# A change to a kernel

A Trainium2 kernel in raw Bass. Each change is traced through the code before it is run; then its result is given, and at the end why.

## The inputs

From the reference program:

~~~python
kernel_name = 'mk_sandwich_d2_jaxref_r4_96a8b0'
~~~

The reference program's inputs, by name, type and shape:

~~~text
L0_attn_x: float32 [2, 2048, 256]
L0_attn_w_attn: float32 [768, 256]
L0_attn_w_proj: float32 [256, 256]
L0_ffn_gate_w: float32 [8, 256]
L0_ffn_w1: float32 [8, 256, 704]
L0_ffn_w2: float32 [8, 704, 256]
L0_ffn_w3: float32 [8, 256, 704]
L0_ffn_sw1: float32 [256, 384]
L0_ffn_sw2: float32 [384, 256]
L0_ffn_sw3: float32 [256, 384]
L1_attn_Wq: float32 [256, 256]
L1_attn_Wk: float32 [256, 256]
L1_attn_Wv: float32 [256, 256]
L1_attn_Wo: float32 [256, 256]
L1_attn_G1: float32 [256, 16]
L1_attn_G2: float32 [16, 256]
L1_attn_gamma: float32 [256]
L1_attn_beta: float32 [256]
L1_attn_theta: float32 [16, 1, 16]
L1_ffn_wf: float32 [256, 256]
L1_ffn_uf: float32 [256, 256]
L1_ffn_bf: float32 [256]
L1_ffn_wi: float32 [256, 256]
L1_ffn_ui: float32 [256, 256]
L1_ffn_bi: float32 [256]
L1_ffn_wc: float32 [256, 256]
L1_ffn_uc: float32 [256, 256]
L1_ffn_bc: float32 [256]
L1_ffn_wo: float32 [256, 256]
L1_ffn_uo: float32 [256, 256]
L1_ffn_bo: float32 [256]
L1_ffn_in_c: float32 [256]
~~~

## The kernel

This version passes the check below. Parts that the changes do not touch are left out, as marked.

~~~python
from contextlib import ExitStack, contextmanager
import numpy as np
import concourse.bass as bass
from concourse import mybir
P = 128
F32 = mybir.dt.float32
F16 = mybir.dt.float16
I32 = mybir.dt.int32
ALU = mybir.AluOpType
ACT = mybir.ActivationFunctionType
AX_X = mybir.AxisListType.X
LANES = (0, 1)
LN_EPS = 1e-5
HEADS, WIN = 16, 64
LATE = 12
@contextmanager
def memory(nc, phase):
    with ExitStack() as stack:
        def sb(name, shape, dt=F32):
            return stack.enter_context(nc.sbuf_tensor(f"{phase}_{name}", list(shape), dt))
        def ps(name, shape):
            return stack.enter_context(nc.psum_tensor(f"{phase}_{name}", list(shape), F32))
        yield sb, ps
def bc(ap, dim, n):
    return ap.unsqueeze(dim).broadcast_to([*ap.shape[:dim], n, *ap.shape[dim:]])
def chunks(ap, k):
    return ap.rearrange("p (k n) -> p k n", k=k)
def kcn(a):
    return a.rearrange("(k p) n -> p k n", p=P)
def semaphores(nc, phase, names):
    return {n: nc.alloc_semaphore(f"{phase}_{n}") for n in names.split()}
def finish(nc, S):
    nc.clear_and_free_semaphores([*S.values()])
    nc.all_engine_barrier()
def tile(step, lag, n):
    return (step - lag,) if 0 <= step - lag < n else ()
def rows(dr, i):
    return dr[i * P:(i + 1) * P, :]
class LayerNorm:
    def __init__(self, sb, name):
        self.st, self.mv = sb(f"{name}_st", [P, 6]), sb(f"{name}_mv", [P, 2])
        self.ve, self.rstd = sb(f"{name}_ve", [P, 1]), sb(f"{name}_rs", [P, 1])
def ln_stats(e, S, tag, i, ln, src):
    e.bn_stats(ln.st[:], src).then_inc(S[f"st{tag}"], 1)
    e.wait_ge(S[f"st{tag}"], i + 1)
    e.bn_aggr(ln.mv[:], ln.st[:]).then_inc(S[f"mv{tag}"], 1)
def ln_rstd(e, S, tag, i, ln, half):
    e.wait_ge(S[f"mv{tag}"], i + 1)
    e.tensor_scalar(ln.ve[:], ln.mv[:, 1:2], LN_EPS, None, ALU.add).then_inc(S[f"ve{tag}"], 1)
    e.wait_ge(S[f"ve{tag}"], i + 1)
    if i >= 2:
        e.wait_ge(S[f"ln{tag}"], i - 1)
    e.tensor_tensor(ln.rstd[:], ln.ve[:], half, ALU.pow).then_inc(S[f"rs{tag}"], 1)
def ln_apply(e, S, tag, i, ln, src, out):
    e.wait_ge(S[f"rs{tag}"], i + 1)
    e.tensor_scalar(out, src, ln.mv[:, 0:1], ln.rstd[:, 0:1], ALU.subtract, ALU.mult).then_inc(S[f"ln{tag}"], 1)
def const_layout(T=4096, C=256, heads=16, experts=8, slots=71):
    p, nt = np.arange(P), T // P
    e, t = np.divmod(np.arange(experts * nt), nt)
    return {
# ... lines 61 to 65 left out
        "rank": np.tile(experts - np.arange(experts), (P, 1)),
        "goes_on": np.tile(t > 0, (P, 1)),
        "one_e": np.ones((P, experts)),
        "slot": np.tile(np.arange(slots), (P, 1)),
        "token": p[:, None] + P * np.arange(nt)[None, :] - T // 2,
        "causal": p[:, None] <= p[None, :],
        "row": np.tile(p, (P, 1)),
    }
class Loads:
    def __init__(self, nc, name, pairs):
        self.pairs, self.sem = pairs, nc.alloc_semaphore(name)
    def start(self, e):
        for dst, src in self.pairs:
            e.dma_start(dst, src).then_inc(self.sem, 16)
    def wait(self, e):
        e.wait_ge(self.sem, 16 * len(self.pairs))
def build(nc, A, dram):
    T, C = A["x"].shape
    KC = C // P
    NT = T // P
    E, F = A["w13"].shape[0] // (2 * C), A["w13"].shape[1]
    KF = -(-F // P)
    SLOTS = (2 * T + E * (P - 1)) // P
# ... lines 89 to 92 left out
    with ExitStack() as keep:
        def sb(name, shape, dt=F32):
            return keep.enter_context(nc.sbuf_tensor(name, list(shape), dt))
# ... lines 96 to 111 left out
        with ExitStack() as moe:
            w13 = moe.enter_context(nc.sbuf_tensor("w13", [P, E, KC, 2 * F], F32))
            assert E * KC == pieces and E * KF % pieces == 0
            def w13_piece(t):
                n, dst = F // P * P, w13[:, t // KC, t % KC, :]
                first, second = (rows(A["w13"], t + (t // KC + part) * KC) for part in range(2))
                return (dst[:, 0:F], first), (dst[:, F:2 * F - n], second[:, n:F]), (dst[:, 2 * F - n:2 * F], second[:, 0:n])
            def w2_piece(w2, t):
                n = E * KF // pieces
                return (w2[:, t * n:(t + 1) * n, :],
                        A["w2"][t * n * P:(t + 1) * n * P, :].rearrange("(k p) n -> p k n", p=P))
            lane_w = moe.enter_context(nc.sbuf_tensor("lane_w", [P, 2, KC, 2 * F], F32))
# ... lines 124 to 132 left out
def local_and_route(nc, A, keep, Sw, x1, xn1, xn1T, ysh, logits, weight, place, source, expert, K, T, C, KC, NT, E, SLOTS,
                    first, others, shared, later, w13_piece, w2_piece):
    assert T <= 4096
    D = C // HEADS
    NB = HEADS // 2
    HC = 64 // D
    RX, RO = 8, 4
    F = A["sw1"].shape[1]
    KF = F // P
    R = 2 * P
    HALF = (T // 2 - LATE // 2 * P) // R
    NG = 2 * HALF
    PIECES = NT // 2
    Q = 4
    G = 2 * NT // Q
    ident, gate = K["ident"], Sw["gateT"]
    outs = " ".join(f"out{r}" for r in range(RO))
    S = semaphores(nc, "wa", f"xa0 xa1 {outs} xno0 xno1 xts0 xts1 w13 set vb_set mv1 rs1 ap1 xnTp xnT k q v k1 km kmg"
                             " qT vb S mx sub exp pTp pTa pTb pv rec yn yTp yT z st2 mv2 ve2 rs2 ln2 xo mv3 rs3 ap3"
                             " x1p x1T lgp lg")
    V = semaphores(nc, "sr", "xt0 xt1 xt2 ha hb hc ga gb gT y yo yst0 yst1 w2"
                             " v e0 e1 x0 x1 pt zero eq hot token rows mm src idx")
    lead = [nc.alloc_semaphore(f"lead{L}") for L in LANES]
    with memory(nc, "wa") as (sb, ps):
# ... lines 157 to 160 left out
        XA = [sb(f"xa{r}", [P, C]) for r in range(RX)]
        XO = [sb(f"xo{r}", [P, C]) for r in range(RO)]
        B = [{} for L in LANES]
# ... lines 164 to 173 left out
    w2 = keep.enter_context(nc.sbuf_tensor("w2", [P, E * (A["w2"].shape[0] // E // P), C], F32))
    slots = [{"xa": keep.enter_context(nc.sbuf_tensor(f"slot_xa{L}", [P, C], F32)),
              "idx": keep.enter_context(nc.sbuf_tensor(f"slot_idx{L}", [P, 1], I32))} for L in LANES]
    bA, bB, bC, bR, pfx, ptot, psrc = bqv, bxk, bS[:, 0], bS[:, 1], bP[:, 0], bP[:, 1], bY
    with memory(nc, "sr") as (sb, ps):
        sw1, sw3, sw2 = (Sw[n] for n in ("sw1", "sw3", "sw2"))
        XT = [Sw[f"xt{r}"] for r in range(3)]
        GT, YO = ([Sw[f"{n}{L}"] for L in LANES] for n in ("g", "yo"))
# ... lines 182 to 195 left out
        Y = bY[:, 0:HEADS * (D + 1)]
        Y3 = Y.rearrange("p (h d) -> p h d", h=HEADS)
        STEPS = NT + 8
        EARLY = 2
        FIRST_HOT = 5
        def hot_groups(q):
            n = (q - FIRST_HOT) * 4
            return (range(n, n + 2), range(n + 2, n + 4)) if 0 <= n < G else ((), ())
        def row0(g):
            return g // HALF * (T // 2) + g % HALF * R
        def pair_at(b):
            return b // 2 % 2 * 4 + b // 4 * 2 + b % 2
        def load_tokens(e, g):
            if g >= 3:
                e.wait_ge(V["hc"], g - 2)
            for L in LANES:
                e.wait_ge(S[f"xts{L}"], 16 * (row0(g) // R + 1))
            e.dma_start(XT[g % 3][:], kcn(xn1T)[:, :, row0(g):row0(g) + R]).then_inc(V[f"xt{g % 3}"], 16)
        def store_shared(e, g):
            e.wait_ge(V["yo"], g + 1)
            e.dma_start(ysh[row0(g):row0(g) + R, :].rearrange("(q p) c -> p q c", p=P),
                        YO[g % 2][:]).then_inc(V[f"yst{g % 2}"], 16)
# ... lines 218 to 264 left out
        def up(e, w, f, g, out):
            for k in range(KC):
                o = e.matmul(out, w[:, k, f * P:(f + 1) * P], XT[g % 3][:, k, :], start=(k == 0), stop=(k == KC - 1))
            return o
# ... lines 269 to 289 left out
        def result(e, g):
            e.wait_ge(V["gT"], g + 1)
            if g >= 1:
                e.wait_ge(V["yo"], g)
            for q in range(2):
                for f in range(KF):
                    o = e.matmul(bR[:, q * C:(q + 1) * C], GT[g % 2][:, f, q * P:(q + 1) * P], sw2[:, f, :],
                                 start=(f == 0), stop=(f == KF - 1))
            o.then_inc(V["y"], 1)
        def sources(e, n):
            d = hot[n % 2]
            e.wait_ge(V["hot"], n + 1)
            e.wait_ge(V["rows"], n + 1)
            for q in range(Q):
                o = e.matmul(psrc[:, 0:SLOTS], d["r"][:, q], d["s"][:, q], start=False, stop=False,
                             skip_group_check=True)
            o.then_inc(V["mm"], 1)
        def tensor(e):
            first.wait(e)
            for s in range(STEPS):
# ... lines 310 to 360 left out
                for i in tile(s, 8, NT):
# ... lines 362 to 367 left out
                    for k in range(KC):
                        o = e.matmul(bP[:, 1, 0:E], B[i % 2]["x1T"][:, k, :], gate[:, k, 0:E], start=(k == 0),
                                     stop=(k == KC - 1))
                    o.then_inc(S["lgp"], 1)
# ... lines 372 to 435 left out
        def vector(e):
            n = 0
            def then(o):
                nonlocal n
                n += 1
                o.then_inc(V["v"], 1)
                e.wait_ge(V["v"], n)
            def one_hot(src, m, out):
                then(e.tensor_reduce(m[:], src[:], AX_X, ALU.max))
                then(e.tensor_tensor(eq[:], src[:], bc(m[:], 2, E), ALU.is_equal))
                then(e.tensor_tensor(eq[:], eq[:], bc(K["rank"], 1, NT), ALU.mult))
                then(e.tensor_reduce(top[:], eq[:], AX_X, ALU.max))
                then(e.tensor_tensor(out[:], eq[:], bc(top[:], 2, E), ALU.is_equal))
            def choose():
                one_hot(logits, m1, pick[0])
                then(e.scalar_tensor_tensor(rest[:], pick[0][:], -3.0e38, logits[:], ALU.mult, ALU.add))
                one_hot(rest, m2, pick[1])
            def weigh():
                e.tensor_tensor(ex[:], logits[:], bc(m1[:], 2, E), ALU.subtract).then_inc(V["x0"], 1)
                e.wait_ge(V["e0"], 1)
                then(e.tensor_reduce(rs[:], ex[:], AX_X, ALU.add))
                then(e.reciprocal(weight[:, 0, :], rs[:]))
                e.tensor_tensor(dm[:], m2[:], m1[:], ALU.subtract).then_inc(V["x1"], 1)
                e.wait_ge(V["e1"], 1)
                then(e.tensor_tensor(weight[:, 1, :], dm[:], weight[:, 0, :], ALU.mult))
                then(e.tensor_tensor(mask[:], pick[0][:].rearrange("p t e -> p e t"),
                                     pick[1][:].rearrange("p t e -> p e t"), ALU.add))
# ... lines 463 to 476 left out
            def places():
                for k in range(2):
                    then(e.tensor_tensor(eq[:], pick[k][:], pos[:].rearrange("p e t -> p t e"), ALU.mult))
                    then(e.tensor_reduce(top[:], eq[:], AX_X, ALU.add))
                    then(e.tensor_copy(place[:, k, :], top[:]))
                    then(e.tensor_scalar(pi[:], place[:, k, :], P - 1, None, ALU.bitwise_and))
                    then(e.tensor_copy(row[:, k, :], pi[:]))
                    then(e.tensor_scalar(pi[:], place[:, k, :], 7, None, ALU.logical_shift_right))
                    then(e.tensor_copy(slot[:, k, :], pi[:]))
            def owners():
                then(e.tensor_tensor(cmp[:], bc(cum[:], 1, SLOTS), bc(K["slot"], 2, E), ALU.is_le))
                then(e.tensor_reduce(se[:], cmp[:], AX_X, ALU.add))
                then(e.tensor_scalar(expert[:], se[:], float(E - 1), None, ALU.min))
                then(e.tensor_copy(token[:], K["token"][:, 0:Q]))
                e.memset(hot[0]["r"][:], 0.0).then_inc(V["zero"], 1)
            def gated(g):
                e.wait_ge(V["ga"], g + 1)
                e.wait_ge(V["gb"], g + 1)
                e.wait_ge(V["hc"], g + 1)
                gt = GT[g % 2]
                e.tensor_tensor(gt[:, 2], gt[:, 2], bB[:, R:2 * R], ALU.mult)
                e.tensor_tensor(gt[:, 0:2], gt[:, 0:2], chunks(bC[:], 2), ALU.mult).then_inc(V["gT"], 1)
            def one_hot_groups(groups):
                for m in groups:
# ... lines 501 to 512 left out
            for s in range(STEPS):
# ... lines 514 to 561 left out
                for i in tile(s, 1, NT):
                    e.wait_ge(S[f"xa{i % 2}"], 16 * (i // 2 + 1))
                    norm_stats(e, S, "1", i, B[i % 2]["ln1"], XA[i % RX][:], 3)
                for i in tile(s, 6, NT):
                    e.wait_ge(S["xo"], i + 1)
                    norm_stats(e, S, "3", i, B[i % 2]["ln3"], XO[i % RO][:], 3)
                if s == NT + 3:
                    gated(0)
# ... lines 570 to 590 left out
        def scalar(e):
            def silu(g):
                e.wait_ge(V["ha"], g + 1)
                if g >= 2:
                    e.wait_ge(V["y"], g - 1)
                e.activation(GT[g % 2][:, 0:2], chunks(bA[:], 2), ACT.Silu).then_inc(V["ga"], 1)
                e.wait_ge(V["hb"], g + 1)
                e.activation(GT[g % 2][:, 2], bB[:, 0:R], ACT.Silu).then_inc(V["gb"], 1)
            def shared_rows(g):
                e.wait_ge(V["y"], g + 1)
                if g >= 2:
                    e.wait_ge(V[f"yst{g % 2}"], 16 * (g // 2))
                e.copy(YO[g % 2][:], chunks(bR[:], 2)).then_inc(V["yo"], 1)
# ... lines 604 to 607 left out
            for s in range(STEPS):
                for i in tile(s, 2, NT):
                    d = B[i % 2]
                    if i >= 2:
                        e.wait_ge(S["xnTp"], i - 1)
                    norm_apply(e, S, "1", i, d["ln1"], XA[i % RX][:], d["xn"][:])
                    e.wait_ge(S["xnTp"], i + 1)
                    if i >= 2:
# ... lines 616 to 677 left out
        def gpsimd(e):
            e.memset(B[1]["vb"][:], 0.0).then_inc(S["set"], 1)
            first.wait(e)
            for s in range(STEPS):
# ... lines 682 to 696 left out
                for i in tile(s, 1, NT):
                    norm_scale(e, S, "1", i, B[i % 2]["ln1"], K["half"], 3)
                for i in tile(s, 6, NT):
                    norm_scale(e, S, "3", i, B[i % 2]["ln3"], K["half"], 3)
# ... lines 701 to 727 left out
def shared_space(W, space, A, C, KC):
    KF, EW, R = A["sw1"].shape[1] // P, A["gateT"].shape[1], 2 * P
    at = 0
    for name, k, n in (("gateT", KC, EW), ("xt0", KC, R), ("xt1", KC, R), ("xt2", KC, R), ("g0", KF, R), ("g1", KF, R),
                       ("yo0", 2, C), ("yo1", 2, C)):
        W[name] = space[:, at:at + k * n].rearrange("p (k n) -> p k n", k=k)
        at += k * n
TWO_PI = 2 * np.pi
TURN_HI = 6.28125
TURN_MID = float(np.float32(round((TWO_PI - TURN_HI) * 2 ** 21) / 2 ** 21))
TURN_LO = float(TWO_PI - TURN_HI - TURN_MID)
TO_INT = 1.5 * 2 ** 23
PI_BELOW = float(np.nextafter(np.float32(np.pi), np.float32(0)))
def experts(nc, xn1, yg, w13, lane_w, w2, slots, lead, source, expert, theta, tables, K, T, C, KC, E, SLOTS, F, later):
    KF = -(-F // P)
    FULL = F // P
    assert F % P == 64
    S = semaphores(nc, "ex", "idx xTp xT h0 h1 si0 si1 g0 g1 y yo yst0 yst1 wa wb"
                             " pos ang trnq trn hi mid lo ahead red cs cst")
    S |= {f"xa{L}": lead[L] for L in LANES}
    with memory(nc, "ex") as (sb, ps):
        hb = [ps(f"hb{i}", [P, 512]) for i in range(4)]
        xb, yb = ps("xb", [P, 512]), ps("yb", [P, 512])
        B = [slots[L] | {n: sb(f"{n}{L}", s) for n, s in (
            ("xT", [P, KC, P]), ("gT", [P, KF, P]), ("yo", [P, C]))} for L in LANES]
        STEPS = SLOTS + 3
        PART = ((0, 3), (3, FULL))
        TURNS = T // 2 // P
        pos, ang = sb("pos", [P, TURNS]), sb("ang", [P, C])
        trn, red, cs = (sb(n, [P, 2, C]) for n in ("trn", "red", "cs"))
        def turn(s, first):
            return ((s - first) // 4,) if s >= first and (s - first) % 4 == 0 and (s - first) // 4 < TURNS else ()
        def gpsimd(e):
            for i in range(2, SLOTS):
                d = B[i % 2]
                e.wait_ge(S["xTp"], i - 1)
                e.tensor_copy(d["idx"][:], source[:, i:i + 1]).then_inc(S["idx"], 1)
                e.wait_ge(S["idx"], i - 1)
                e.indirect_dma_start(d["xa"][:], None, xn1,
                                     bass.IndirectOffsetOnAxis(ap=d["idx"][:, 0:1], axis=0)).then_inc(S[f"xa{i % 2}"], 16)
        def sync(e):
            for i in range(SLOTS):
                e.wait_ge(S["yo"], i + 1)
                e.dma_start(rows(yg, i), B[i % 2]["yo"][:]).then_inc(S[f"yst{i % 2}"], 16)
                for u in turn(i, 8):
                    e.wait_ge(S["cs"], u + 1)
                    e.dma_start(rows(tables, u), cs[:].rearrange("p x c -> p (x c)")).then_inc(S["cst"], 16)
            for L in LANES:
                e.wait_ge(S[f"yst{L}"], 16 * ((SLOTS + 1 - L) // 2))
            e.wait_ge(S["cst"], 16 * TURNS)
        def fetch(e, i, k, done):
            if i >= 2:
                e.wait_ge(S["h1"], i - 1)
            x = e.value_load(expert[0:1, i:i + 1], min_val=0, max_val=E - 1)
            dst, src = lane_w[:, i % 2, k:k + 1], w13[:, bass.ds(x, 1), k, :]
            (e.tensor_copy(dst, src) if k else e.copy(dst, src)).then_inc(S[done], 1)
        def up(e, i, at, out):
            for k in range(KC):
                o = e.matmul(out, lane_w[:, i % 2, k, at:at + P], B[i % 2]["xT"][:, k, :], start=(k == 0), stop=(k == KC - 1))
            return o
# ... lines 788 to 823 left out
        def copies(e, s):
            for i in tile(s, 1, SLOTS):
                e.wait_ge(S["xTp"], i + 1)
                if i >= 2:
                    e.wait_ge(S["h1"], i - 1)
                e.copy(B[i % 2]["xT"][:], chunks(xb[:, 0:C], KC)).then_inc(S["xT"], 1)
                fetch(e, i, 0, "wa")
            for i in tile(s, 3, SLOTS):
                e.wait_ge(S["y"], i + 1)
                if i >= 2:
                    e.wait_ge(S[f"yst{i % 2}"], 16 * (i // 2))
                e.copy(B[i % 2]["yo"][:], yb[:, 0:C]).then_inc(S["yo"], 1)
# ... lines 836 to 869 left out
        def less(e, part, src, done):
            e.scalar_tensor_tensor(red[:], trn[:], -part, src, ALU.mult, ALU.add).then_inc(S[done], 1)
# ... lines 872 to 910 left out
def attention_weights(sb, A, C, KC):
    W = {n: sb(f"la_{n}", s) for n, s in (
        ("wqk", [P, KC, 2 * C]), ("wvg", [P, KC, 2 * C]), ("wo", [P, KC, C]),
        ("g1", [P, KC, P]), ("g2", [P, C]),
        ("gamma", [P, C]), ("beta", [P, C]), ("theta", [P, C]))}
    return W, ([(W[n][:], kcn(A[a])) for n, a in (("wqk", "Wqk"), ("wo", "Wo"), ("g1", "G1"))]
               + [(W["wvg"][:, :, 0:C], kcn(A["Wv"])), (W["g2"][:], A["G2"])]
               + [(W[n][:], A[n].partition_broadcast(P)) for n in ("gamma", "beta", "theta")])
def recurrence_weights(sb, A, C, KC):
    names = ("wf", "wi", "wc", "wo", "uf", "ui", "uc", "uo")
    W = {n: sb(n, [P, KC, C]) for n in names}
    W |= {"bias": sb("bias", [P, 3, KC]), "c_start": sb("c_start", [P, KC]), "bo": sb("bo_row", [P, C])}
    return W, ([(W[n][:], kcn(A[n])) for n in names]
               + [(W["bias"][:, g, :], A[n]) for g, n in enumerate(("bf", "bi", "bc"))]
               + [(W["c_start"][:], A["in_c"]), (W["bo"][:], A["bo"].partition_broadcast(P))])
class Norm:
    def __init__(self, sb, name):
        self.st, self.mv = sb(f"{name}_st", [P, 6]), sb(f"{name}_mv", [P, 2])
        self.ve, self.rs, self.nm = (sb(f"{name}_{n}", [P, 1]) for n in ("ve", "rs", "nm"))
def norm_stats(e, S, tag, i, ln, src, columns):
    if i >= 2:
        e.wait_ge(S[f"rs{tag}"], columns * (i - 1))
    e.bn_stats(ln.st[:], src).then_inc(S[f"mv{tag}"], 1)
    e.wait_ge(S[f"mv{tag}"], 2 * i + 1)
    e.bn_aggr(ln.mv[:], ln.st[:]).then_inc(S[f"mv{tag}"], 1)
def norm_scale(e, S, tag, i, ln, half, columns):
    n = columns * i
    e.wait_ge(S[f"mv{tag}"], 2 * i + 2)
    e.tensor_scalar(ln.ve[:], ln.mv[:, 1:2], LN_EPS, None, ALU.add).then_inc(S[f"rs{tag}"], 1)
    e.wait_ge(S[f"rs{tag}"], n + 1)
    if i >= 2:
        e.wait_ge(S[f"ap{tag}"], i - 1)
    e.tensor_tensor(ln.rs[:], ln.ve[:], half, ALU.pow).then_inc(S[f"rs{tag}"], 1)
    if columns == 3:
        e.wait_ge(S[f"rs{tag}"], n + 2)
        e.tensor_scalar(ln.nm[:], ln.mv[:, 0:1], ln.rs[:, 0:1], -1.0, ALU.mult, ALU.mult).then_inc(S[f"rs{tag}"], 1)
def norm_apply(e, S, tag, i, ln, src, dst):
    e.wait_ge(S[f"rs{tag}"], 3 * i + 3)
    e.activation(dst, src, ACT.Identity, scale=ln.rs[:, 0:1], bias=ln.nm[:, 0:1]).then_inc(S[f"ap{tag}"], 1)
def attention_recurrence(nc, A, W, w, Sw, xn1T, x1, ysh, yg, weight, place, tables, K, T, C, KC, later, gates):
    CH = 4
    HD = C // HEADS
    HALF = T // 2
    NT = T // P
    PAIRS = NT // 2
    G = ("f", "i", "c")
# ... lines 957 to 961 left out
    S = semaphores(nc, "la", f"{dma} {ln} zero g1p g1T g12p g12 uc0 b0 bias y0 y1 x2 xnTp xnT qkp qks vgp v th gt qr kr"
                             " tq tk qT kT en em0 em1 em2 em3 O oT U st z y ga xo wTp wT gfi nfi fi gc nc ig fc cc uo"
                             " ucb o hb h ho fx0 fx1 fx2 fx3 fst0 fst1 fh1 fh3 fs fg fy fo")
    with memory(nc, "la") as (sb, ps):
        wqk, wvg, wo, g1, g2, gamma, beta = (W[n] for n in ("wqk", "wvg", "wo", "g1", "g2", "gamma", "beta"))
        g1T, bs = sb("g1T", [P, C]), sb("bs", [P, 2, 3, KC])
        c0, bo = w["c_start"], w["bo"]
        X2, XO = ([sb(f"{n}{r}", [P, C]) for r in range(8)] for n in ("x2_", "xo_"))
        YG = [[sb(f"a{k}_{r}", [P, C]) for r in range(4)] for k in range(2)]
        sw1, sw3, sw2 = (Sw[n] for n in ("sw1", "sw3", "sw2"))
        SF = A["sw1"].shape[1]
        SK = SF // P
        FX = [sb(f"fx{r}", [P, KC, P]) for r in range(4)]
        FG, FO = ([sb(f"{n}{L}", z) for L in LANES] for n, z in (("fg", [P, SK, P]), ("fo", [P, C])))
        WT = [sb(f"wT{r}", [P, KC, P]) for r in range(4)]
        CS = [sb(f"cs{L}", [P, 2, C]) for L in LANES]
        B, H = [], []
        for L in LANES:
            d = {n: sb(f"{n}{L}", s) for n, s in (
                ("xa", [P, C]), ("ys", [P, C]), ("ym", [P, C]), ("zm", [P, C]),
                ("xn", [P, C]), ("xnT", [P, KC, P]), ("gt", [P, C]), ("qks", [P, 2, C]),
                ("qr", [P, 2 * C]), ("kr", [P, 2 * C]), ("qT", [P, CH, P]), ("kT", [P, CH, P]),
                ("v", [P, HEADS, 2 * HD]), ("state", [P, CH, 64]), ("em", [P, 4, CH, P]), ("oT", [P, KC, P]),
                ("y", [P, C]), ("yn", [P, C]), ("yb", [P, C]), ("zn", [P, C]), ("w", [P, C]),
                ("fi", [P, 2 * KC, P]), ("c", [P, KC, P]), ("ig", [P, KC, P]))}
# ... lines 987 to 989 left out
            H.append({n: sb(f"{n}{L}", s) for n, s in (
                ("c1", [P, KC, P]), ("c2", [P, KC, P]), ("fc", [P, KC, P]), ("ucb", [P, C]), ("h", [P, 2, C]),
                ("hst", [P, 2, 6]), ("hmv", [P, 2, 2]), ("hve", [P, 2]), ("hrs", [P, 2]))})
        bE = ps("E", [P, 4, 512])
        bO, bX, bG, bH = ps("O", [P, 512]), ps("X", [P, 512]), ps("G", [P, 512]), ps("H", [P, 512])
        STEPS = NT + 14
        def at(i):
            return i // 2 * P + i % 2 * HALF
        def rows2(dr, i):
            return dr[at(i):at(i) + P, :]
        def late(s):
            return tuple(range(2 * s, 2 * s + 2)) if 0 <= s < 3 else (s + 3,) if 3 <= s < LATE - 3 else ()
        def late_banks(j):
            return (bE[:, 0], bE[:, 3], bE[:, 2, 0:C]) if j < 6 and j % 2 else (bG[:], bH[:], bO[:, C:2 * C])
        def pair(s, lag):
            t = s - lag
            return (t // 2,) if t >= 0 and t % 2 == 0 and t // 2 < PAIRS else ()
        def late_rows(e, j):
            if j >= 4:
                e.wait_ge(S["fh3"], j - 3)
            r0 = at(NT - LATE + j)
            e.dma_start(FX[j % 4][:], kcn(xn1T)[:, :, r0:r0 + P]).then_inc(S[f"fx{j % 4}"], 16)
# ... lines 1012 to 1022 left out
                    e.dma_start(d["ys"][:], rows2(ysh, i)).then_inc(S[f"ys{L}"], 16)
                    if i >= 2:
                        e.wait_ge(S["x2"], i - 1)
                    e.dma_start(d["xa"][:], rows2(x1, i)).then_inc(S[f"xa{L}"], 16)
                if s == 2:
                    gates.start(e)
                for j in late(s + 1):
                    late_rows(e, j)
                for j in late(s - 1):
                    e.wait_ge(S["fo"], j + 1)
                    e.dma_start(rows2(ysh, NT - LATE + j), FO[j % 2][:]).then_inc(S[f"fst{j % 2}"], 16)
                for u in pair(s, 2):
                    if u >= 2:
                        e.wait_ge(S["kr"], 2 * u - 2)
                    e.dma_start(CS[u % 2][:].rearrange("p x c -> p (x c)"), rows(tables, u)).then_inc(S[f"cs{u % 2}"], 16)
                for u in pair(s, 13):
                    e.wait_ge(S["ho"], u + 1)
                    for q in range(2):
                        e.dma_start(rows2(out, 2 * u + q), H[u % 2]["h"][:, q]).then_inc(S[f"out{u % 2}"], 16)
            for L in LANES:
                e.wait_ge(S[f"out{L}"], 32 * (PAIRS // 2))
        def gate(e, t, names, bank, at0):
            u = t // 2
            for n, (g, name) in enumerate(names):
                for m in range(KC):
                    o = bank[:, at0 + (n * KC + m) * P:at0 + (n * KC + m + 1) * P]
                    for k in range(KC):
                        z = e.matmul(o, w["w" + name][:, k, m * P:(m + 1) * P], WT[t % 4][:, k, :], start=(k == 0),
                                     stop=(t % 2 == 0 and k == KC - 1))
                    if t % 2:
                        for k in range(KC):
                            z = e.matmul(o, w["u" + name][:, k, m * P:(m + 1) * P], H[u % 2]["c1"][:, k, :],
                                         start=False, stop=(k == KC - 1))
            return z
        def tensor(e):
            later.wait(e)
            for k in range(KC):
                o = e.transpose(bX[:, k * P:(k + 1) * P], g1[:, k, :], ident)
            o.then_inc(S["g1p"], 1)
            e.wait_ge(S["g1T"], 1)
            for k in range(KC):
                o = e.matmul(bE[:, 1, k * C:(k + 1) * C], g1T[:, k * P:(k + 1) * P], g2[:], start=True, stop=True)
            o.then_inc(S["g12p"], 1)
            for s in range(STEPS):
                for i in tile(s, 4, NT):
                    d = B[i % 2]
# ... lines 1069 to 1075 left out
                    for k in range(KC):
                        o = e.matmul(bE[:, 0], d["xnT"][:, k, :], wqk[:, k, :], start=(k == 0), stop=(k == KC - 1))
                    o.then_inc(S["qkp"], 1)
                    if i >= 1:
                        e.wait_ge(S["em1"], i)
                    for k in range(KC):
                        o = e.matmul(bE[:, 1], d["xnT"][:, k, :], wvg[:, k, :], start=(k == 0), stop=(k == KC - 1))
                    o.then_inc(S["vgp"], 1)
                for i in tile(s, 5, NT):
# ... lines 1085 to 1091 left out
                    if i >= 1:
                        e.wait_ge(S["oT"], i)
                    if i >= 2:
                        e.wait_ge(S["st"], i - 1)
                    for t in tile(s, 10, NT):
                        e.wait_ge(S["nc"], t + 1)
                    for c in range(CH):
                        e.matmul(bO[64 * (c % 2):64 * (c % 2) + 64, (c // 2) * P:(c // 2 + 1) * P],
                                 d["state"][:, c, :], d["qT"][:, c, :], start=(c < 2), stop=False,
# ... lines 1101 to 1107 left out
                    for h in range(HEADS):
                        r, c = h % 4, h // 4
                        o = e.matmul(bE[32 * r:32 * r + 32, 2, c * HD:(c + 1) * HD], d["kr"][:, 32 * h:32 * h + 32],
                                     d["v"][:, h, HD * (h % 2):HD * (h % 2) + HD], start=True, stop=True,
                                     skip_group_check=True)
                    o.then_inc(S["U"], 1)
                for j in late(s):
                    e.wait_ge(S[f"fx{j % 4}"], 16 * (j // 4 + 1))
                    if j >= 1:
                        e.wait_ge(S["fg"], j - 1 if j < 6 else j)
                    for w_up, bank, done in zip((sw1, sw3), late_banks(j), ("fh1", "fh3")):
                        for f in range(SK):
                            for k in range(KC):
                                o = e.matmul(bank[:, f * P:(f + 1) * P], w_up[:, k, f * P:(f + 1) * P], FX[j % 4][:, k, :],
                                             start=(k == 0), stop=(k == KC - 1))
                        o.then_inc(S[done], 1)
                for t in tile(s, 9, NT):
                    e.wait_ge(S["wT"], t + 1)
                    if t >= 1:
                        e.wait_ge(S["nfi"], t)
                    if t % 2:
                        e.wait_ge(S["cc"], t)
                        gate(e, t, ((0, "f"),), bG, 0)
                    else:
                        gate(e, t, ((0, "f"), (1, "i")), bG, 0).then_inc(S["gfi"], 1)
                for i in tile(s, 5, NT):
                    d = B[i % 2]
                    e.wait_ge(S["oT"], i + 1)
                    for k in range(KC):
                        o = e.matmul(bE[:, 3, 0:C], d["oT"][:, k, :], wo[:, k, :], start=(k == 0), stop=(k == KC - 1))
                    o.then_inc(S["z"], 1)
                for i in tile(s, 8, NT):
                    e.wait_ge(S["ap3"], i + 1)
                    e.wait_ge(S["xnT"], min(i + 5, NT))
                    if i >= 1:
                        e.wait_ge(S["wT"], i)
                    for k in range(KC):
                        o = e.transpose(bX[:, C + k * P:C + (k + 1) * P], B[i % 2]["w"][:, k * P:(k + 1) * P], ident)
                    o.then_inc(S["wTp"], 1)
                for i in tile(s, 3, NT):
                    e.wait_ge(S["apx"], i + 1)
                    if i >= 1:
                        e.wait_ge(S["xnT"], i)
                    else:
                        e.wait_ge(S["g1T"], 1)
                    if i >= 6:
                        e.wait_ge(S["wT"], i - 5)
                    for k in range(KC):
                        o = e.transpose(bX[:, k * P:(k + 1) * P], B[i % 2]["xn"][:, k * P:(k + 1) * P], ident)
                    o.then_inc(S["xnTp"], 1)
                for i in tile(s, 4, NT):
                    d = B[i % 2]
                    e.wait_ge(S["qr"], i + 1)
                    if i == 0:
                        e.wait_ge(S["fo"], 6)
                        e.wait_ge(S["fg"], 6)
                    if i >= 1:
                        e.wait_ge(S["st"], i)
                    for c in range(CH):
                        o = e.transpose(bE[:, 2, c * P:(c + 1) * P], d["qr"][:, c * P:(c + 1) * P], ident)
                    o.then_inc(S["tq"], 1)
                    e.wait_ge(S["kr"], i + 1)
                    if i >= 1:
                        e.wait_ge(S["y"], i)
                    for c in range(CH):
                        o = e.transpose(bE[:, 3, c * P:(c + 1) * P], d["kr"][:, c * P:(c + 1) * P], ident)
                    o.then_inc(S["tk"], 1)
                for u in pair(s, 11):
                    e.wait_ge(S["cc"], 2 * u + 2)
                    e.wait_ge(S["nc"], 2 * u + 2)
                    e.wait_ge(S["oT"], min(2 * u + 7, NT))
                    for k in range(KC):
                        o = e.matmul(bO[:, C:2 * C], H[u % 2]["c2"][:, k, :], w["uo"][:, k, :], start=(k == 0),
                                     stop=(k == KC - 1))
                    o.then_inc(S["uo"], 1)
                    if u >= 1:
                        e.wait_ge(S["hb"], u)
                    else:
                        e.wait_ge(S["b0"], 1)
                    for q in range(2):
                        for k in range(KC):
                            o = e.matmul(bH[:, q * C:(q + 1) * C], WT[(2 * u + q) % 4][:, k, :], w["wo"][:, k, :],
                                         start=(k == 0), stop=(k == KC - 1))
                    o.then_inc(S["o"], 1)
                for t in tile(s, 9, NT):
                    if t % 2:
                        gate(e, t, ((1, "i"),), bG, C).then_inc(S["gfi"], 1)
                for i in tile(s, 4, NT):
                    d = B[i % 2]
                    e.wait_ge(S["gt"], i + 1)
                    e.wait_ge(S["qT"], i + 1)
                    e.wait_ge(S["kT"], i + 1)
                    for c in range(CH):
                        for r in range(4):
                            o = e.matmul(bE[:, r, c * P:(c + 1) * P], d["kT"][32 * r:32 * r + 32, c, :],
                                         d["qT"][32 * r:32 * r + 32, c, :], start=True, stop=True)
                    o.then_inc(S["en"], 1)
                for t in tile(s, 9, NT):
                    e.wait_ge(S["oT"], min(t + 5, NT))
                    if t >= 1:
                        e.wait_ge(S["nc"], t)
                    if t >= 2 and t % 2 == 0:
                        e.wait_ge(S["ucb"], t // 2)
                    gate(e, t, ((2, "c"),), bO, C).then_inc(S["gc"], 1)
                for j in late(s):
                    e.wait_ge(S["fg"], j + 1)
# ... lines 1214 to 1226 left out
        def vector(e):
# ... lines 1228 to 1230 left out
            for s in range(STEPS):
# ... lines 1232 to 1239 left out
                for i in tile(s, 5, NT):
# ... lines 1241 to 1244 left out
                    for r in range(4):
                        e.tensor_tensor(d["em"][:, r], chunks(bE[:, r], CH), bc(K["causal"], 1, CH),
                                        ALU.mult).then_inc(S[f"em{r}"], 1)
                for i in tile(s, 4, NT):
# ... lines 1249 to 1252 left out
                    for x, n in enumerate(("qr", "kr")):
                        if i >= 2:
                            e.wait_ge(S["tq" if n == "qr" else "U"], i - 1)
                        if i >= 2 and n == "kr":
                            e.wait_ge(S["tk"], i - 1)
                        e.tensor_tensor(d[n][:].rearrange("p (h x d) -> p h x d", h=HEADS, x=2),
# ... lines 1259 to 1289 left out
                for i in tile(s, 5, NT):
                    st = B[i % 2]["state"]
                    if i == 0:
                        e.wait_ge(S["zero"], 4)
                    e.wait_ge(S["U"], i + 1)
                    for r in range(4):
                        at_r = slice(32 * r, 32 * r + 32)
                        o = e.tensor_tensor(st[at_r, :, HD * r:HD * r + HD], st[at_r, :, HD * r:HD * r + HD],
                                            chunks(bE[at_r, 2, 0:CH * HD], CH), ALU.add)
                    o.then_inc(S["st"], 1)
                for i in tile(s, 1, NT):
                    d, L, t = B[i % 2], i % 2, i // 2 + i % 2 * PAIRS
                    e.wait_ge(S[f"a0{i % 4}"], 16 * (i // 4 + 1))
                    e.wait_ge(S[f"ys{L}"], 16 * (i // 2 + 1))
                    if i >= 2:
                        e.wait_ge(S["ap0"], i - 1)
                    e.scalar_tensor_tensor(d["ym"][:], YG[0][i % 4][:], weight[:, 0, t:t + 1], d["ys"][:], ALU.mult,
                                           ALU.add).then_inc(S["y0"], 1)
                    e.wait_ge(S[f"a1{i % 4}"], 16 * (i // 4 + 1))
                    e.wait_ge(S["y0"], i + 1)
                    e.scalar_tensor_tensor(d["ym"][:], YG[1][i % 4][:], weight[:, 1, t:t + 1], d["ym"][:], ALU.mult,
                                           ALU.add).then_inc(S["y1"], 1)
                    e.wait_ge(S["y1"], i + 1)
                    norm_stats(e, S, "0", i, d["ln0"], d["ym"][:], 3)
                for j in late(s):
                    e.wait_ge(S["fs"], j + 1)
                    e.wait_ge(S["fh3"], j + 1)
                    e.tensor_tensor(FG[j % 2][:], FG[j % 2][:], chunks(late_banks(j)[1][:, 0:SF], SK), ALU.mult).then_inc(S["fg"], 1)
                for i in tile(s, 5, NT):
                    d = B[i % 2]
                    e.wait_ge(S["z"], i + 1)
                    e.wait_ge(S["gt"], i + 1)
                    e.tensor_tensor(d["y"][:], bE[:, 3, 0:C], d["gt"][:], ALU.mult).then_inc(S["y"], 1)
                    e.wait_ge(S["y"], i + 1)
                    norm_stats(e, S, "1", i, d["ln1"], d["y"][:], 2)
                for u in pair(s, 12):
                    p = H[u % 2]
                    e.wait_ge(S["h"], u + 1)
                    for q in range(2):
                        o = e.bn_stats(p["hst"][:, q], p["h"][:, q])
                    o.then_inc(S["mvh"], 1)
                    e.wait_ge(S["mvh"], 2 * u + 1)
                    for q in range(2):
                        o = e.bn_aggr(p["hmv"][:, q], p["hst"][:, q])
                    o.then_inc(S["mvh"], 1)
                for i in tile(s, 6, NT):
                    d, n = B[i % 2], B[i % 2]["ln1"]
                    e.scalar_tensor_tensor(d["yn"][:], d["y"][:], n.mv[:, 0:1], gamma[:], ALU.subtract,
                                           ALU.mult).then_inc(S["ga"], 1)
                    e.wait_ge(S["ga"], i + 1)
                    e.wait_ge(S["rs1"], 2 * i + 2)
                    if i >= 2:
                        e.wait_ge(S["ap2"], i - 1)
                    e.scalar_tensor_tensor(d["yb"][:], d["yn"][:], n.rs[:], beta[:], ALU.mult,
                                           ALU.add).then_inc(S["ap1"], 1)
                    e.wait_ge(S["ap1"], i + 1)
                    norm_stats(e, S, "2", i, d["ln2"], d["yb"][:], 3)
                for i in tile(s, 2, NT):
                    e.wait_ge(S["x2"], i + 1)
                    norm_stats(e, S, "x", i, B[i % 2]["lnx"], X2[i % 8][:], 3)
                for i in tile(s, 7, NT):
                    e.wait_ge(S["xo"], i + 1)
                    norm_stats(e, S, "3", i, B[i % 2]["ln3"], XO[i % 8][:], 3)
                for u in pair(s, 11):
                    p = H[u % 2]
# ... lines 1355 to 1361 left out
        def gate_functions(e, t):
            d, step = B[t % 2], t % 2
            e.wait_ge(S["gfi"], t + 1)
            if t >= 2:
                e.wait_ge(S["cc"], t - 1)
            for g in range(2):
                for m in range(KC):
                    o = e.activation(d["fi"][:, g * KC + m], bG[:, (g * KC + m) * P:(g * KC + m + 1) * P], ACT.Tanh,
                                     scale=0.5, bias=bs[:, step, g, m:m + 1])
            o.then_inc(S["nfi"], 1)
            e.wait_ge(S["nfi"], t + 1)
            e.activation(d["fi"][:], d["fi"][:], ACT.Copy, scale=0.5, bias=0.5).then_inc(S["fi"], 1)
        def scalar(e):
# ... lines 1375 to 1377 left out
            e.wait_ge(S["g12p"], 1)
            e.copy(wvg[:, :, C:2 * C], chunks(bE[:, 1], KC)).then_inc(S["g12"], 1)
            for s in range(STEPS):
                if s == 9:
# ... lines 1382 to 1393 left out
                for i in tile(s, 2, NT):
                    d = B[i % 2]
                    if i >= 2:
                        e.wait_ge(S["x2"], i - 1)
                    norm_apply(e, S, "0", i, d["ln0"], d["ym"][:], d["zm"][:])
                for i in tile(s, 7, NT):
                    d = B[i % 2]
# ... lines 1401 to 1408 left out
                for i in tile(s, 4, NT):
                    d = B[i % 2]
                    pair_v = d["v"][:].rearrange("p (b h) d -> p b (h d)", h=2)
                    src = bE[:, 1, 0:C].rearrange("p (b h d) -> p b h d", h=2, d=HD)
                    e.wait_ge(S["qkp"], i + 1)
                    if i >= 2:
                        e.wait_ge(S["kr"], i - 1)
                    e.activation(d["qks"][:], chunks(bE[:, 0], 2), ACT.Silu).then_inc(S["qks"], 1)
                    e.wait_ge(S["vgp"], i + 1)
                    if i == 0:
# ... lines 1419 to 1425 left out
                    o.then_inc(S["v"], 1)
                    e.activation(d["gt"][:], bE[:, 1, C:2 * C], ACT.Tanh, scale=0.5).then_inc(S["th"], 1)
                    e.wait_ge(S["th"], i + 1)
                    e.activation(d["gt"][:], d["gt"][:], ACT.Copy, scale=0.5, bias=0.5).then_inc(S["gt"], 1)
                for i in tile(s, 5, NT):
                    e.wait_ge(S["O"], i + 1)
                    if i >= 2:
                        e.wait_ge(S["z"], i - 1)
                    e.copy(B[i % 2]["oT"][:], chunks(bO[:, 0:C], KC)).then_inc(S["oT"], 1)
                for i in tile(s, 3, NT):
                    d = B[i % 2]
# ... lines 1437 to 1466 left out
                for i in tile(s, 4, NT):
                    d = B[i % 2]
                    e.wait_ge(S["tq"], i + 1)
                    if i >= 2:
                        e.wait_ge(S["O"], i - 1)
                    e.copy(d["qT"][:], chunks(bE[:, 2], CH)).then_inc(S["qT"], 1)
                    e.wait_ge(S["tk"], i + 1)
                    if i >= 2:
                        e.wait_ge(S["en"], i - 1)
                    e.copy(d["kT"][:], chunks(bE[:, 3], CH)).then_inc(S["kT"], 1)
                for t in tile(s, 9, NT):
                    if t % 2:
                        gate_functions(e, t)
        def gather(e, i):
            t = i // 2 + i % 2 * PAIRS
            if i >= 4:
                e.wait_ge(S["y1"], i - 3)
            for k in range(2):
                e.indirect_dma_start(YG[k][i % 4][:], None, yg, bass.IndirectOffsetOnAxis(
                    ap=place[:, k, t:t + 1], axis=0)).then_inc(S[f"a{k}{i % 4}"], 16)
        def gpsimd(e):
# ... lines 1488 to 1493 left out
            for s in range(STEPS):
                for i in tile(s, 6, NT):
                    norm_scale(e, S, "1", i, B[i % 2]["ln1"], half, 2)
                for i in tile(s, 2, NT):
                    d = B[i % 2]
# ... lines 1499 to 1518 left out
                for i in tile(s, 1, NT):
                    norm_scale(e, S, "0", i, B[i % 2]["ln0"], half, 3)
                for i in tile(s, 6, NT):
                    norm_scale(e, S, "2", i, B[i % 2]["ln2"], half, 3)
# ... lines 1523 to 1542 left out
def inputs(given):
    def g(name):
        return np.asarray(given[name])
    def t(name):
        return np.ascontiguousarray(g(name).T)
    def padded(a, shape):
        out = np.zeros(shape, a.dtype)
        out[:a.shape[0], :a.shape[1]] = a
        return out
# ... lines 1552 to 1559 left out
    d |= {"Wqk": np.concatenate([g(att + "Wq"), g(att + "Wk")], 1), "theta": g(att + "theta").reshape(-1)}
    d |= {n: t(rec + n) for n in ("wf", "wi", "wc", "wo", "uf", "ui", "uc", "uo")}
    d |= {n: np.ascontiguousarray(g(rec + n).reshape(-1, P).T) for n in ("bf", "bi", "bc", "in_c")}
    d["bo"] = g(rec + "bo")
    d["consts"] = np.concatenate([np.asarray(v, np.float32) for v in const_layout().values()], 1)
    return d
def kernel(**given):
# ... lines 1567 to 1570 left out
    for name, a in inputs(given).items():
        arrays[f"in_{name}"] = a
        A[name] = nc.dram_tensor(f"in_{name}", a.shape, mybir.dt.from_np(a.dtype), kind="ExternalInput").ap()
    shape = given["L0_attn_x"].shape
    A["out"] = nc.dram_tensor("out", [shape[0] * shape[1], shape[2]], F32, kind="ExternalOutput").ap()
    def dram(name, shape, dt):
        return nc.dram_tensor(name, list(shape), dt, kind="Internal").ap()
# ... lines 1578 to 1581 left out
~~~

## The check

Each version is built for the chip and then run in the instruction-level simulator with its race detector on. The run must end, and the outputs must be finite and agree with the reference within bounds. A version can fail by a data race, a semaphore race, a deadlock, NaN or inf, wrong values, a read of memory that it has not written, or a refusal by the build. The simulator fills memory that was never written with NaN and refuses most reads of bytes that still belong to an earlier tile. The race detector takes semaphore waits and drains, with what follows from them, as order. Queue order serves between TensorE's matmuls and transposes, except in the row-tile case below; on another engine it does not order a compute instruction's write after an earlier compute instruction's read, whatever the distance. It also counts as data races, when nothing orders them, two engines on one PSUM bank and 32-partition quadrant, reads included; two matmuls from different row tiles of one tiling mode into one bank and quadrant; and two Pool instructions in which different Q7 cores both read or both write the same 16 partitions, the cores being counted from each operand's start partition. A wait on an engine's compute instruction covers its earlier compute instructions. Most reads of SBUF or PSUM bytes last written under another tensor's name are refused, padding included.

## Change 1, to the kernel above

~~~diff
--- before.py
+++ after.py
@@ -1167,9 +1167,9 @@
                         o = e.transpose(bE[:, 2, c * P:(c + 1) * P], d["qr"][:, c * P:(c + 1) * P], ident)
                     o.then_inc(S["tq"], 1)
                     e.wait_ge(S["kr"], i + 1)
-                    if i >= 1:
-                        e.wait_ge(S["y"], i)
-                    for c in range(CH):
+                    for c in (2, 3, 0, 1):
+                        if c == 0 and i >= 1:
+                            e.wait_ge(S["y"], i)
                         o = e.transpose(bE[:, 3, c * P:(c + 1) * P], d["kr"][:, c * P:(c + 1) * P], ident)
                     o.then_inc(S["tk"], 1)
                 for u in pair(s, 11):
@@ -1309,19 +1309,21 @@
                     e.wait_ge(S["y0"], i + 1)
                     e.scalar_tensor_tensor(d["ym"][:], YG[1][i % 4][:], weight[:, 1, t:t + 1], d["ym"][:], ALU.mult,
                                            ALU.add).then_inc(S["y1"], 1)
+                for i in tile(s, 5, NT):
+                    d = B[i % 2]
+                    e.wait_ge(S["z"], i + 1)
+                    e.wait_ge(S["gt"], i + 1)
+                    e.tensor_tensor(d["y"][:], bE[:, 3, 0:C], d["gt"][:], ALU.mult).then_inc(S["y"], 1)
+                for i in tile(s, 1, NT):
                     e.wait_ge(S["y1"], i + 1)
-                    norm_stats(e, S, "0", i, d["ln0"], d["ym"][:], 3)
+                    norm_stats(e, S, "0", i, B[i % 2]["ln0"], B[i % 2]["ym"][:], 3)
                 for j in late(s):
                     e.wait_ge(S["fs"], j + 1)
                     e.wait_ge(S["fh3"], j + 1)
                     e.tensor_tensor(FG[j % 2][:], FG[j % 2][:], chunks(late_banks(j)[1][:, 0:SF], SK), ALU.mult).then_inc(S["fg"], 1)
                 for i in tile(s, 5, NT):
-                    d = B[i % 2]
-                    e.wait_ge(S["z"], i + 1)
-                    e.wait_ge(S["gt"], i + 1)
-                    e.tensor_tensor(d["y"][:], bE[:, 3, 0:C], d["gt"][:], ALU.mult).then_inc(S["y"], 1)
                     e.wait_ge(S["y"], i + 1)
-                    norm_stats(e, S, "1", i, d["ln1"], d["y"][:], 2)
+                    norm_stats(e, S, "1", i, B[i % 2]["ln1"], B[i % 2]["y"][:], 2)
                 for u in pair(s, 12):
                     p = H[u % 2]
                     e.wait_ge(S["h"], u + 1)
~~~

### Trace

1. The hunks.
 - Hunk 1 (`tensor`, tile(s,4)): the `kr` transposes into `bE[:, 3, ...]` run in chunk order 2, 3, 0, 1. The wait `S["y"] >= i` now stands before chunk 0 only.
 - Hunk 2a (`vector`): the gated multiply reading `bE[:, 3, 0:C]` and incrementing `S["y"]` moves up, between `y1` and the wait on `y1`.
 - Hunk 2b: `norm_stats "0"` moves to a second tile(s,1) loop after it.
 - Hunk 2c: `norm_stats "1"` stays in place after the late block, with its `y` wait.

2. Hunk 1, geometry. `bE = ps("E", [P, 4, 512])` holds four fp32 rows of 512, so each index is one 2 KiB bank per partition. With C=256, from `const_layout`'s default and `CH*P` = 512 = `2*C`, `z` lies in columns 0–255 of bank 3. Chunks 2 and 3 are columns 256–511 of the same bank. The bytes are disjoint from those of `z`, while the bank and all four quadrants are shared.

3. Hunk 1, first trip at s=4, i=0. No `y` wait exists in either version and no earlier `z` exists. `fo >= 6` and `fg >= 6` are awaited before the transposes, covering the odd late groups j=1,3,5 that use `bE[:, 3]`. Nothing suspicious there.

4. Trip s=5, i=1. TensorE issues `z` of tile 0 into `bE[:, 3, 0:C]`, then later the `tq` transposes of tile 1, waits `S["kr"] >= 2`, then transposes chunks 2 and 3 of bank 3 with no `y` wait. VectorE waits `S["z"] >= 1` and reads `bE[:, 3, 0:C]` for tile 0, incrementing `y` to 1. Question: does any wait between `z` and chunk 2 imply that this read has finished?
 - `S["qr"] >= 2` and `S["kr"] >= 2`: the printed Vector operations that write these tiles stand in the tile(s,4) loop, ahead of the moved multiply. Their increment lines are left out. The omitted Vector region (1259–1289) also precedes the multiply in step 5.
 - `S["st"] >= 1`: the state addition of tile 0 precedes the multiply too, in the printed order.
 - `S["apx"] >= 3` for tile 2: its statistics are issued in Vector's step 4, before step 5's multiply.
 - `xnT`, `wT` and `ap3` concern earlier work: at s=5, `xnT >= 2` is for tile 1, and tile(s,8) is empty.
 None reaches `y` of tile 0. A wait on an instruction covers earlier ones, not the later multiply.

5. Middle and last trips. At s=20, i=16, the missing wait is `y >= 16`, for tile 15. `kr >= 17` and `st >= 16` again end before Vector's multiply of tile 15 in step 20. `ap3` for tile 12 rests on statistics of Vector step 19, and `apx` for tile 17 likewise. With NT=32, the last is s=35, i=31, with the same arrangement against tile 30. So the pair is unordered for i = 1 to 31.

6. Is an unordered pair at disjoint columns harmful? The Trainium skill's PSUM page says a TensorE write and a VectorE access in one bank and quadrant collide whatever the columns, with wrong reads. The check counts that as a data race. Chunks 2 and 3 can run while Vector is still reading `z`; waiting before chunk 0 comes too late for them. This follows through to failure.

7. Remaining part of hunk 1: `o` is the transpose of chunk 1, last issued, and `tk` rides on it. The skill's TensorE page states that MATMULs complete in program order, so `tk` covers all four chunks. The earlier `em3` readers of bank 3 precede `kr` in Vector's printed order.

8. Hunk 2a, deadlock. Could the multiply, now ahead of `fg`, wait on a `z` that needs that `fg`? At s=5, late(5) is j=8, and its matmuls before `z` wait `fg >= 8`, supplied by j=7 in Vector's step 4. TensorE's `fg >= 9` stands at the end of step 5, after `z`. No cycle in the printed lines; the omitted scalar lines are not guessed at.

9. Hunks 2b and 2c. `norm_stats "0"` keeps `S["y1"] >= i + 1`, and its consumer, scalar tile(s,2), runs a step later. The gpsimd tile(s,1) scale waits on `mv0`, which now also needs Vector to pass `z` and `gt`. `norm_stats "1"` keeps `S["y"] >= i + 1`. Overwriting `d["y"]` at tile i follows tile i−2's reader, whose `ga` was awaited in step s−1. Increment counts are unchanged, and no operand's engine or memory changes.

10. Weighing: one fault, from step 4. TensorE's chunk 2 and 3 transposes of tile i are unordered with VectorE's read of tile i−1's `z` in the same bank, first at s=5. The Vector reordering closes cleanly and, although it issues the read earlier, creates no order for TensorE. The forecast is a data race as a PSUM bank conflict.

Verdict before the run: it fails with a data race (chance of passing: 4 in 100).

### Result

The version failed with a data race.

~~~text
PsumBankConflict: PSUM bank conflict (core 0): DVE READ(la_E) and the earlier PE WRITE(la_E) both use PSUM bank 3, partitions 0-31, and nothing orders them: the earlier instruction is PE instruction #4259 and engine DVE is only synchronized with PE instructions through #4251.
Prior Instruction I-24705 :  PE Matmult out=[dt.float32@la_E_set+1920:[[2048, 128], [1, 128]]] in=[dt.float32@consts_set:[[1020, 128], [1, 128]], dt.float32@la_kr1_set+384:[[512, 128], [1, 128]]] start_tensor_calc=True stop_tensor_calc=True is_transpose=True tile_size=(128, 128) tile_position=(0, 0) 
Current Instruction I-20512 : DVE TensorTensor wait:S[la_gt]>=1 out=[dt.float32@la_y0_set:[[256, 128], [1, 256]]] in=[dt.float32@la_E_set+1536:[[2048, 128], [1, 256]], dt.float32@la_gt0_set:[[256, 128], [1, 256]]] op=AluOpType.mult  update:S[la_y]++1
~~~

## Trying a fix

Step 4 found it: I-24705 writes chunk 3 of `kr1` (1920 = 3*512 + 384), tile 1, while I-20512 reads tile 0's `z` at 1536, same bank. The loop-inner `c == 0` condition set it off; `S["y"] >= i` must precede chunk 2.

~~~diff
--- before.py
+++ after.py
@@ -1168,7 +1168,7 @@
                     o.then_inc(S["tq"], 1)
                     e.wait_ge(S["kr"], i + 1)
+                    if i >= 1:
+                        e.wait_ge(S["y"], i)
                     for c in (2, 3, 0, 1):
-                        if c == 0 and i >= 1:
-                            e.wait_ge(S["y"], i)
                         o = e.transpose(bE[:, 3, c * P:(c + 1) * P], d["kr"][:, c * P:(c + 1) * P], ident)
                     o.then_inc(S["tk"], 1)
~~~

Every transpose into bank 3 now follows the multiply that read the previous tile's `z`, so the pair is ordered for i = 1 to 31. The chunk order and the earlier multiply stay. The wait could close a cycle only if Vector needed these transposes before its multiply; its printed waits there concern `z`, `gt`, `U` and older work. Counts are unchanged. The left-out Vector lines and the moved statistics leave a small risk. Chance of passing: 95 in 100.

The patched version passed the check.

The run confirms that the one moved wait clears the conflict and exposes no second one; the patched version was not run on a chip. The patch cures the fault and gives up the early start of chunks 2 and 3, leaving their order without purpose. The forecast's "and older work" is false: Vector also waits on `a0`, `ys` and `a1` for tile s-1, which is newer, though in the printed lines no bank 3 transpose feeds them.

## Why change 1 failed

The rule comes from the check: two engines on one PSUM bank and quadrant need an order, whatever the columns. Before the change, `e.wait_ge(S["y"], i)` stood ahead of the whole loop and protected every chunk.

A chip would go wrong too if the two accesses overlapped in time: the Trainium skill's PSUM page has such a pair raise `PSUM_COLLISION`, with reads mostly wrong. Actual overlap was not run on a chip.

The trace in hindsight. Step 4 decided it, with step 2's shared bank and step 6's rule.

Step 4 leaned partly on left-out increments for `qr` and `kr`; the result settles that they give no order for tile 1. The same gap at later tiles, from step 5, is not shown by the run, which stopped at its first conflict.

Step 8's absence of a deadlock rested partly on left-out scalar lines. The patched version keeps the same Vector order, waits earlier on TensorE and ran to its end, which bears step 8 out.

To carry over. When a wait is moved inside a loop of PSUM writes so that some columns go first, check whether those columns share a bank and quadrant with another engine's pending read or write that nothing else orders. Disjoint columns give no protection there.
